# A change to a kernel

A Trainium2 kernel in raw Bass for eight cores. Each change is traced through the code before it is run; then its result is given, and at the end why.

## The inputs

From the reference program:

~~~python
kernel_name = 'mk_decoder_preln_d1_seqx_r8_2d7449'
~~~

The reference program's inputs, by name, type and shape, before any split over the cores:

~~~text
x: float32 [2, 256, 512]
ctx_4096: float32 [2, 512, 512]
L0_attn_norm_w: float32 [512]
L0_attn_in_proj_w: float32 [18560, 512]
L0_attn_conv_w: float32 [10240, 4]
L0_attn_conv_b: float32 [10240]
L0_attn_dt_bias: float32 [128]
L0_attn_A_log: float32 [128]
L0_attn_Dp: float32 [128]
L0_attn_gnorm_w: float32 [8192]
L0_attn_out_proj_w: float32 [512, 8192]
L0_xattn_x1_scale: float32 [1]
L0_xattn_x1_zp: float32 [1]
L0_xattn_x2_scale: float32 [1]
L0_xattn_x2_zp: float32 [1]
L0_ffn_W_up: float32 [512, 512]
L0_ffn_gate_w: float32 [4, 512]
L0_ffn_expert_bias: float32 [4]
L0_ffn_lora_A: float32 [4, 8, 512]
L0_ffn_lora_B: float32 [4, 512, 8]
~~~

## The kernel

This version passes the check below. Parts that the changes do not touch are left out, as marked.

~~~python
from contextlib import ExitStack
import numpy as np
import concourse.bass as bass
from concourse import mybir
P = 128
D_MODEL = 512
HALF = D_MODEL // 2
KT = D_MODEL // P
SEQS, SEQ = 2, 256
CORES = 8
OWN = SEQS * SEQ // CORES
WIN = SEQ
HIST = WIN - OWN
GROUPS = 8
LAST = GROUPS - 1
WARM_UP = 44
FIRST_WARM_UP = 56
GCH = 1024
PAIRS = GCH // P
BLOCK = GCH // 2
HB = 8
HD = 64
DUO = 4 * HD
DUOS = PAIRS // 2
# ... lines 25 to 28 left out
QRAW = 5
TAPS = 4
CONVS = 2 + PAIRS
EPS = 1e-5
EXPERTS, RANK = 4, 8
LORA = EXPERTS * RANK
NZ = LORA + EXPERTS
ROUND = float(2 ** 23)
MID = 128.0
# ... lines 38 to 43 left out
def past(eng, s, count):
    if count > 0:
        eng.wait_ge(s, count)
class Steps:
    def __init__(self, sem, names):
        self.sem, self.names, self.made = sem, list(names), 0
    def did(self, ins, name):
        assert self.names[self.made] == name, (self.names[self.made], name)
        self.made += 1
        ins.then_inc(self.sem, 1)
    def until(self, name):
        return self.sem, self.names.index(name) + 1
def decoder_program(nc, x_win, live_in, w_hid, w_bc, w_gate, w_dt, conv_tab, d_tab, gn_tab, nw_tab, dtb_tab,
                    alog_tab, w_out, ctx_in, w_up, w_z, lora_b, consts, acs_rows, out):
    with ExitStack() as stack:
        def sem(name):
            return stack.enter_context(nc.semaphore(name))
        top = [(nc.sbuf_base + 63) // 64 * 64]
        def put(name, shape, dt=F32, at=top):
            size = int(np.prod(shape[1:])) * (2 if dt == BF16 else 4)
            t = nc.alloc_sbuf_tensor_at(name, shape, dt, offset=at[0])
            at[0] += (size + 31) // 32 * 32
            return t
        ident = put("ident", [P, P])
        ident_bf = put("ident_bf", [P, P], BF16)
        pair = put("pair", [P, P])
# ... lines 70 to 79 left out
        gn_all = put("gn_all", [P, GROUPS, PAIRS])
        d_all = put("d_all", [P, GROUPS, HB])
        cst = put("cst", [P, 8])
# ... lines 83 to 97 left out
        eacs_col = put("eacs_col", [P, GROUPS, HB])
# ... lines 99 to 114 left out
        acc = put("acc", [OWN, D_MODEL], at=early)
        n_t = put("n_t", [OWN, D_MODEL], at=early)
        col = put("col", [OWN, D_MODEL], at=early)
        nrm = put("nrm", [OWN, D_MODEL], at=early)
        assert early[0] <= top[0]
        bc_raw = put("bc_raw", [P, 2, 2, D_MODEL])
        hid_raw = put("hid_raw", [P, HRAW, 4, D_MODEL])
        gate_raw = put("gate_raw", [P, QRAW, GCH])
        wo_raw = put("wo_raw", [P, QRAW, 2, D_MODEL])
        w_hi = put("w_hi", [P, WRING, D_MODEL], F32R)
        w_lo = put("w_lo", [P, WRING, D_MODEL], F32R)
# ... lines 126 to 131 left out
        hcf = put("hcf", [P, 2, DUOS, 2, 4 * HD])
        rows = put("rows", [P, 2, HB, OWN])
        dec = put("dec", [P, HB, OWN])
        mix = put("mix", [P, HB, OWN])
        skip = put("skip", [P, HB, OWN])
        thg = put("thg", [P, BLOCK])
        gate = put("gate", [P, BLOCK])
        y_old = put("y_old", [P, BLOCK])
        y_sum = put("y_sum", [P, BLOCK])
# ... lines 141 to 147 stand in the diff
        lvl2 = put("lvl2", [P, KT, D_MODEL], BF16)
# ... lines 149 to 166 stand in the diff
        hit = put("hit", [OWN, EXPERTS])
        turn = put("turn", [OWN, EXPERTS])
        zm = put("zm", [OWN, LORA])
        zm_t = put("zm_t", [LORA, OWN])
        res = put("res", [P, HALF])
# ... lines 172 to 174 left out
        ps_p = [bank("ps_p0"), bank("ps_p1")]
        ps_t = [bank("ps_t0"), bank("ps_t1")]
        ps_g, ps_s, ps_d, ps_o = bank("ps_g"), bank("ps_s"), bank("ps_d"), bank("ps_o")
# ... lines 178 to 191 left out
        stored = sem("stored")
        pool_pre = Steps(sem("pool_pre"), (
# ... lines 194 to 196 left out
        vec_pre = Steps(sem("vec_pre"), (
# ... lines 198 to 202 left out
        act_pre = Steps(sem("act_pre"), (
            "warm", "hf0", "hf1", "hhi0", "hhi1", "conv_half", "exp_a", "abs", "ex", "fex", "acs_twice", "eacs_twice"))
        pe_pre = Steps(sem("pe_pre"), ("turn_h0", "turn_h1", "dt", "tables"))
# ... lines 206 to 213 left out
        hcf_made = sem("hcf_made")
# ... lines 215 to 223 left out
        yold_made = sem("yold_made")
        ydiag_made = sem("ydiag_made")
        yold_scaled = sem("yold_scaled")
        ysum_made = sem("ysum_made")
        yg_made = sem("yg_made")
        gate_projected = sem("gate_projected")
        gate_tanh = sem("gate_tanh")
        gate_made = sem("gate_made")
        ssq_made = sem("ssq_made")
        ss_summed = sem("ss_summed")
        ss_kept = sem("ss_kept")
        rstd_made = sem("rstd_made")
        y_turned = sem("y_turned")
# ... lines 237 to 243 stand in the diff
        lvl2_made = sem("lvl2_made")
        pe_tail = Steps(sem("pe_tail"), ("col", "joined", "lvl1_turned", "row", "x", "n_turned", "z", "zm_turned",
                                         "ffn"))
# ... lines 247 to 254 stand in the diff
            return SLOTS * g + 1 + d
        def slots(body, start=0):
            for g in range(start, GROUPS + 2):
                for i in range(SLOTS):
                    body(g, i, SLOTS * g + i)
        def tiles_of(k):
            g, i = divmod(k, SLOTS)
            if not has(g):
# ... lines 263 to 270 left out
        def turn_bank(g, at):
            return ps_t[at % 2]
        DUO3, BC, DUO0, DUO1, YT, DUO2 = range(6)
        block = stack.enter_context(nc.Block())
        @block.sync
        def _(sp):
            def load_bc(g):
                past(sp, proj_made, slot(g - 2, -1) + 1)
                sp.dma_start(bc_raw[:, g % 2], w_bc[g]).then_inc(bc_in[g % 2], 16)
            def load_hid(g, half):
# ... lines 281 to 283 left out
                sp.dma_start(hid_raw[:, m % HRAW], w_hid[m]).then_inc(hid_in[m % HRAW], 16)
            def load_gate(g):
                first = 0 if g == 0 else KT * g + QRAW - KT
                for n in range(first, min(KT * (g + 1) + QRAW - KT, KT * GROUPS)):
                    past(sp, gate_projected, n - QRAW + 1)
                    sp.dma_start(gate_raw[:, n % QRAW], w_gate[n]).then_inc(gate_in[n % QRAW], 16)
            def load_wo(g):
                first = 0 if g == 0 else 4 * g + QRAW - 4
                for n in range(first, min(4 * (g + 1) + QRAW - 4, 4 * GROUPS)):
                    past(sp, out_made, n - QRAW + 1)
                    sp.dma_start(wo_raw[:, n % QRAW], w_out[n]).then_inc(wo_in[n % QRAW], 16)
            def load_rows(g):
                past(sp, diff_made, g - 1)
                for b in range(2):
                    src = acs_rows[2 * g + b:2 * g + b + 1].to_broadcast([OWN, HB, OWN])
                    sp.dma_start(rows[b * OWN:(b + 1) * OWN, g % 2], src).then_inc(rows_in[g % 2], 16)
            for b in range(2):
                sp.dma_start(xt[:, b], x_win[b * P:(b + 1) * P]).then_inc(x_in[b], 16)
            load_bc(0)
            sp.dma_start(wdt[:], w_dt).then_inc(wdt_in, 16)
# ... lines 304 to 310 left out
            sp.wait_ge(*vec_pre.until("acs_own"))
            sp.dma_start(acs_rows.rearrange("b h t -> (b h) t"), acs_h[:, HIST:WIN]).then_inc(rows_out, 16)
            sp.wait_ge(rows_out, 16)
            load_rows(0)
            load_rows(1)
            for g in range(1, GROUPS + 1):
                if has(g):
                    load_gate(g)
                if has(g + 1):
# ... lines 320 to 322 left out
                if has(g + 1):
                    load_bc(g + 1)
                    load_hid(g + 1, 1)
                    load_rows(g + 1)
                if g == 1:
                    sp.wait_ge(*pool_pre.until("residual"))
                    sp.dma_start(ctx_raw[:], ctx_in).then_inc(ctx_loaded, 16)
                if g == 4:
# ... lines 331 to 338 stand in the diff
            pool_pre.did(nc.gpsimd.memset(half_f[:], -0.5), "half")
            for ap, name in ((ident, "zero_ident"), (ident_bf, "zero_ident_bf"), (pair, "zero_pair")):
                pool_pre.did(nc.gpsimd.memset(ap[:], 0.0), name)
            pool_pre.did(nc.gpsimd.memset(upper[:], 1.0), "ones_upper")
            pool_pre.did(nc.gpsimd.memset(one_row[:], 1.0), "one_row")
# ... lines 344 to 347 left out
            for ap, name in ((ident, "ident"), (ident_bf, "ident_bf")):
                pool_pre.did(nc.gpsimd.affine_select(out=ap[:], in_=ap[:], compare_op=ALU.not_equal, fill=1.0, base=0,
                                                     pattern=[[-1, P]], channel_multiplier=1), name)
            for n, base in enumerate((0, OWN, -OWN)):
                pool_pre.did(nc.gpsimd.affine_select(out=pair[:], in_=pair[:], compare_op=ALU.not_equal, fill=1.0,
                                                     base=base, pattern=[[-1, P]], channel_multiplier=1), f"pair{n}")
                pool.wait_ge(*pool_pre.until(f"pair{n}"))
# ... lines 355 to 357 left out
            for b in range(2):
                own = slice(b * OWN, (b + 1) * OWN)
# ... lines 360 to 390 left out
            def skip_mixed(g):
                pool.wait_ge(dt_mixed, g + 1)
                pool.wait_ge(skip_made, g + 1)
                nc.gpsimd.tensor_tensor(mix[:], mix[:], skip[:], ALU.add).then_inc(mix_made, 1)
# ... lines 395 to 423 left out
            for n in range(2):
                pool.wait_ge(*vec_tail.until(f"var{n}"))
# ... lines 426 to 428 left out
        def _(act):
            act.dma_start(nw[:], nw_tab).then_inc(nw_in, 16)
            act.dma_start(live[:], live_in.to_broadcast([P, WIN])).then_inc(dt_tabs_in, 16)
# ... lines 432 to 447 left out
            for k in range(2):
                act_pre.did(nc.scalar.activation(h_f[:, k, :], ps_t[0][:, k * WIN:(k + 1) * WIN], ACT.Copy,
                                                 scale=nw[:, k:k + 1]), f"hf{k}")
# ... lines 451 to 461 left out
            def tap(g, i, k):
# ... lines 463 to 469 left out
                for c, at, to, n in parts:
                    ins = nc.scalar.activation(cacc[:, k % 2, to:to + n], src[:, at:at + n], ACT.Identity,
                                               bias=conv_all[:, g, c, TAPS:TAPS + 1],
                                               scale=conv_all[:, g, c, TAPS - 1:TAPS])
                ins.then_inc(tapped, 1)
            def tanh_conv(i, k):
                act.wait_ge(conved, 6 * (k + 1))
                n = WIN + OWN if i == 0 else 2 * WIN
                nc.scalar.activation(ps_p[k % 2][:, 0:n], cacc[:, k % 2, 0:n], ACT.Tanh).then_inc(conv_tanh, 1)
            def keep_cb_old(g):
                act.wait_ge(cb_made, g + 1)
                past(act, yold_made, g)
                nc.scalar.copy(cb_old[:].rearrange("j t i -> j (t i)"), ps_t[BC % 2][:, 0:2 * OWN]
                               ).then_inc(cb_old_made, 1)
            def decay(g):
                act.wait_ge(diff_made, g + 1)
                nc.scalar.activation(dec[:], dec[:], ACT.Relu, scale=-1.0).then_inc(fall_made, 1)
                act.wait_ge(fall_made, g + 1)
                nc.scalar.activation(dec[:], dec[:], ACT.Exp, scale=-1.0).then_inc(decay_made, 1)
            def tanh_gate(g):
                act.wait_ge(gate_projected, KT * (g + 1))
# ... lines 491 to 499 stand in the diff
                    act.wait_ge(ctx_loaded, 16)
                nc.scalar.activation(ctx_raw[:, k], ctx_raw[:, k], ACT.Relu, scale=inv[:, 1:2], bias=cst[:, 3:4]
                                     ).then_inc(ctx_scaled, 1)
            def context_levels(k):
                act.wait_ge(ctx_rounded, k + 1)
                nc.scalar.activation(lvl2[:, k], ctx_raw[:, k], ACT.Identity, bias=unround[:, 0:1]
                                     ).then_inc(lvl2_made, 1)
            def step_sizes():
                act.wait_ge(*pe_pre.until("dt"))
                act_pre.did(nc.scalar.activation(dt_abs[:], ps_o[:, 0:WIN], ACT.Abs, bias=dtb[:, 0:1]), "abs")
                act.wait_ge(*act_pre.until("abs"))
                act_pre.did(nc.scalar.activation(ex[:], dt_abs[:], ACT.Exp, scale=-1.0), "ex")
            def factors():
                act.wait_ge(*vec_pre.until("acs_own"))
                act_pre.did(nc.scalar.activation(fex[:], acs_h[:, 0:HIST], ACT.Exp, scale=-1.0,
                                                 bias=acs_h[:, HIST - 1:HIST]), "fex")
                own = acs_h[:, HIST:WIN].unsqueeze(1).to_broadcast([P, 2, OWN])
                act_pre.did(nc.scalar.activation(colsrc[:, 0], own, ACT.Copy), "acs_twice")
                act_pre.did(nc.scalar.activation(colsrc[:, 2], own, ACT.Exp), "eacs_twice")
            def step(g, i, k):
# ... lines 520 to 524 left out
                if k == 0:
                    for dst, src in ((gn_all, gn_tab), (cst, consts.to_broadcast([P, 8]))):
                        act.dma_start(dst[:], src).then_inc(late_tabs_in, 16)
                    for b in range(2):
                        act.dma_start(d_all[b * OWN:(b + 1) * OWN], d_tab[b:b + 1].to_broadcast([OWN, GROUPS, HB])
# ... lines 530 to 532 left out
                if i == 2 and has(g):
# ... lines 534 to 536 left out
                if i == 3 and has(g - 1):
# ... lines 538 to 540 left out
                if has(g):
                    tanh_conv(i, k)
                if i == (4 if g == LAST else 3) and has(g):
                    tanh_gate(g)
                if i == 3 and has(g) and g:
                    decay(g)
                if k == SLOTS:
                    decay(0)
                if k == 2:
                    factors()
# ... lines 551 to 564 stand in the diff
                nc.tensor.matmul(dst, hi, h_hi[:, k, :], start=first, stop=False)
                nc.tensor.matmul(dst, lo, h_hi[:, k, :], start=False, stop=False)
                return nc.tensor.matmul(dst, hi, h_lo[:, k, :], start=False, stop=last)
            def keep_warm(bank, n):
                for _ in range(n):
                    nc.tensor.matmul(bank[:, 0:P], ident_bf[:], ident_bf[:], start=True, stop=True)
            pe.wait_ge(*pool_pre.until("ident_bf"))
            keep_warm(ps_g, FIRST_WARM_UP)
            pe.wait_ge(*pool_pre.until("ident"))
            for b in range(2):
                pe.wait_ge(*vec_pre.until(f"hs{b}"))
                for k in range(KT):
                    at = (k % 2) * WIN + b * P
                    ins = nc.tensor.transpose(ps_t[k // 2][:, at:at + P], hs[:, b, k * P:(k + 1) * P], ident[:])
# ... lines 579 to 632 left out
            def turn_duo(g, d, at):
                k = slot(g, d)
                pe.wait_ge(silu_made, k + 1)
                if at == DUO3:
                    past(pe, yt_kept, g)
                    past(pe, hcf_made, DUOS * g + 1)
                elif at == DUO0:
                    past(pe, hcf_made, DUOS * g)
# ... lines 641 to 643 left out
                else:
                    pe.wait_ge(hcf_made, DUOS * g + 2)
                for c in range(2):
                    for t in range(2):
                        ins = nc.tensor.transpose(ps_t[at % 2][:, (2 * c + t) * P:(2 * c + t + 1) * P],
                                                  hid[:, k % 2, t, c * P:(c + 1) * P], ident[:])
                ins.then_inc(turned, 1)
# ... lines 651 to 657 stand in the diff
                    for b, part in enumerate(rows):
                        dst = ps_s[b * OWN:(b + 1) * OWN, at].rearrange("i (d c) -> i d c", c=DUO)
# ... lines 660 to 670 stand in the diff
                        own = slice(b * OWN, (b + 1) * OWN)
# ... lines 672 to 679 stand in the diff
                    n = KT * g + k
                    pe.wait_ge(gate_in[n % QRAW], 16 * (n // QRAW + 1))
                    for b in range(2):
                        ins = nc.tensor.matmul(ps_g[b * OWN:(b + 1) * OWN, :], h_f[:, k, HIST:WIN],
                                               gate_raw[:, n % QRAW, b * BLOCK:(b + 1) * BLOCK],
                                               start=(k == 0), stop=(k == KT - 1))
                    ins.then_inc(gate_projected, 1)
            def turn_y(g):
                pe.wait_ge(yg_made, g + 1)
                pe.wait_ge(hcf_made, DUOS * (g + 1) + (1 if has(g + 1) else 0))
# ... lines 690 to 704 stand in the diff
                                               wo_raw[:, n % QRAW, b, :], start=(s == 0), stop=(s == 3))
                    ins.then_inc(out_made, 1)
            def column_sums():
                pe.wait_ge(lvl2_made, KT)
                past(pe, silu_made, SLOTS * GROUPS)
                for k in range(KT):
                    ins = nc.tensor.matmul(ps_p[1][0:OWN, :], ones_bf[:], lvl2[:, k, :], start=(k == 0),
                                           stop=(k == KT - 1))
                pe_tail.did(ins, "col")
            def step(g, i, k):
                c = g - 1
                if k == 0:
                    project_steps()
                if has(g):
                    project(g, i, k)
                if i == 0:
# ... lines 721 to 742 stand in the diff
                        turn_duo(g, 0, DUO0)
                if i == 3:
                    if has(g):
                        project_gate(g)
                    if g == 0:
                        turn_duo(g, 0, DUO0)
# ... lines 749 to 765 stand in the diff
            keep_warm(ps_p[0], WARM_UP // 2)
            pe.wait_ge(out_added, GROUPS)
# ... lines 768 to 777 stand in the diff
                ins = nc.tensor.matmul(ps_t[1][0:OWN, 0:1], lvl1_t[:, k, :], ones_bf[:, 0:1], start=(k == 0),
                                       stop=(k == KT - 1))
            pe_tail.did(ins, "row")
            for k in range(KT):
                ins = nc.tensor.matmul(ps_g[0:OWN, :], lvl1_t[:, k, :], lvl2[:, k, :], start=(k == 0),
                                       stop=(k == KT - 1))
            pe_tail.did(ins, "x")
            keep_warm(ps_s, WARM_UP // 4)
            halves = [(slice(b * OWN, (b + 1) * OWN), slice(b * HALF, (b + 1) * HALF)) for b in range(2)]
            pe.wait_ge(*vec_tail.until("acc"))
            for to, c in halves:
                nc.tensor.matmul(ps_s[to, 0:HALF], ident[0:OWN, 0:OWN], acc[:, c], start=True, stop=False)
            keep_warm(ps_p[0], WARM_UP // 4)
            pe.wait_ge(*vec_tail.until("nrm"))
            for k in range(KT):
                ins = nc.tensor.transpose(ps_t[0][:, k * OWN:(k + 1) * OWN], nrm[:, k * P:(k + 1) * P],
                                          ident[0:OWN, 0:OWN])
            pe_tail.did(ins, "n_turned")
            pe.wait_ge(*act_tail.until("nt_kept"))
            pe.wait_ge(ffn_in, 48)
            for k in range(KT):
                ins = nc.tensor.matmul(ps_d[0:OWN, 0:NZ], n_tt[:, k, :], wz[:, k, :], start=(k == 0),
# ... lines 800 to 809 stand in the diff
            pe_tail.did(ins, "ffn")
        @block.vector
        def _(dve):
            def after(steps, name):
                dve.wait_ge(*steps.until(name))
            for b in range(2):
# ... lines 816 to 820 left out
                vec_pre.did(nc.vector.tensor_scalar(ms_e[:, b:b + 1], mv[:, b, 1:2], 1.0 + EPS, EPS * EPS, ALU.mult,
                                                    ALU.add), f"ms{b}")
            vec_pre.did(nc.vector.tensor_scalar_add(var_e[:], mv[:, 1, 1:2], EPS), "var")
            for b in range(2):
                after(pool_pre, f"scale{b}")
# ... lines 826 to 840 left out
            def conv(g, i, k):
                dve.wait_ge(tapped, k + 1)
                src = ps_p[k % 2]
                for j in range(1, TAPS):
                    for t in range(2):
# ... lines 846 to 854 left out
                        nc.vector.scalar_tensor_tensor(
                            out=dst, in0=seen, scalar=conv_all[:, g, c, TAPS - 1 - j:TAPS - j], in1=dst,
                            op0=ALU.mult, op1=ALU.add).then_inc(conved, 1)
            def silu(k):
# ... lines 859 to 861 left out
                if i == 0:
# ... lines 863 to 865 left out
                    for dst, a, z in parts:
                        ins = nc.vector.scalar_tensor_tensor(out=dst, in0=th[:, a:z], scalar=1.0,
                                                             in1=cacc[:, k % 2, a:z], op0=ALU.add, op1=ALU.mult)
                else:
# ... lines 870 to 873 left out
                    for to, at, n in low if i <= 2 else ((0, 0, WIN),):
                        ins = nc.vector.scalar_tensor_tensor(
# ... lines 876 to 878 left out
            def keep_hid(g, d, at):
                dve.wait_ge(turned, slot(g, d) + 1)
                past(dve, ydiag_made, g - 1)
                nc.vector.tensor_tensor(
                    hcf[:, g % 2, d].rearrange("t c (h p) -> t (c h) p", h=4),
                    ps_t[at % 2][:].rearrange("t (s p) -> t s p", s=8),
                    f_tab[:, g, d].rearrange("t c h -> t (c h)").unsqueeze(2).to_broadcast([P, 8, HD]), ALU.mult
                ).then_inc(hcf_made, 1)
            def keep_cb(g):
# ... lines 888 to 890 left out
                past(dve, cb_mixed, g)
                nc.vector.tensor_tensor(cb[:], ps_t[BC % 2][:, 2 * P:2 * P + OWN], causal[:], ALU.mult
                                        ).then_inc(cb_made, 1)
            def mix_cb(g):
                dve.wait_ge(decay_made, g + 1)
                dve.wait_ge(cb_made, g + 1)
                past(dve, ydiag_made, g)
                nc.vector.tensor_tensor(mix[:], dec[:], cb[:].unsqueeze(1).to_broadcast([P, HB, OWN]), ALU.mult
                                        ).then_inc(cb_mixed, 1)
            def outputs(g):
                dve.wait_ge(yold_made, g + 1)
                nc.vector.tensor_tensor(y_old[:].rearrange("i (h p) -> i h p", h=HB),
                                        ps_s[:].rearrange("i (h p) -> i h p", h=HB),
                                        eacs_col[:, g, :].unsqueeze(2).to_broadcast([P, HB, HD]), ALU.mult
                                        ).then_inc(yold_scaled, 1)
                dve.wait_ge(ydiag_made, g + 1)
                dve.wait_ge(yold_scaled, g + 1)
                nc.vector.tensor_tensor(y_sum[:], ps_d[:], y_old[:], ALU.add).then_inc(ysum_made, 1)
                dve.wait_ge(ysum_made, g + 1)
                dve.wait_ge(gate_made, g + 1)
# ... lines 911 to 916 stand in the diff
                if g == 0:
                    dve.wait_ge(late_tabs_in, 16 * 4)
                nc.vector.tensor_tensor(
                    y_t[:].rearrange("c s b i -> c (s b) i"), ps_t[YT % 2][:].rearrange("c (s i) -> c s i", s=8),
                    gn_all[:, g, :].unsqueeze(2).to_broadcast([P, 8, OWN]), ALU.mult).then_inc(yt_kept, 1)
            def silu_gate(g):
                dve.wait_ge(gate_tanh, g + 1)
                past(dve, yg_made, g)
                nc.vector.scalar_tensor_tensor(out=gate[:], in0=thg[:], scalar=1.0, in1=ps_g[:], op0=ALU.add,
                                               op1=ALU.mult).then_inc(gate_made, 1)
            def keep_squares(g):
                dve.wait_ge(ss_summed, g + 1)
                past(dve, rstd_made, g)
                nc.vector.tensor_scalar(ss_g[:], ps_d[:, 0:1], 1.0 / GCH, 4 * EPS, ALU.mult, ALU.add
                                        ).then_inc(ss_kept, 1)
            def add_out(g):
                dve.wait_ge(out_made, 4 * (g + 1))
                dve.wait_ge(rstd_made, g + 1)
                if g:
                    dve.wait_ge(out_added, g)
                else:
                    after(pool_pre, "residual")
                nc.vector.scalar_tensor_tensor(out=osum[:], in0=ps_o[:], scalar=rstd_g[:, 0:1], in1=osum[:],
                                               op0=ALU.mult, op1=ALU.add).then_inc(out_added, 1)
# ... lines 941 to 986 left out
            def tables():
                after(pe_pre, "tables")
                turned_f = [ps_s[:, j * P:(j + 1) * P].rearrange("t (g d h) -> t g d h", d=DUOS, h=4) for j in range(3)]
                vec_pre.did(nc.vector.tensor_copy(f_tab[:, :, :, 0, :], turned_f[0]), "tab_f0")
                for b in range(2):
                    duos = slice(2 * b, 2 * b + 2)
                    vec_pre.did(nc.vector.tensor_copy(f_tab[:, :, duos, 1, :], turned_f[1 + b][:, :, duos, :]),
                                f"tab_f{b + 1}")
                for j, (tab, src) in enumerate(((acs_col, ps_s[:, 3 * P:4 * P]), (dt_col, ps_d[:, 0:P]),
                                                (eacs_col, ps_d[:, P:2 * P]))):
                    for b in range(2):
                        own = slice(b * OWN, (b + 1) * OWN)
                        vec_pre.did(nc.vector.tensor_copy(
                            tab[own], src[own, :].rearrange("t (g b h) -> t g b h", b=2, h=HB)[:, :, b, :]),
                            f"tab_c{2 * j + b}")
                after(vec_pre, "tab_c5")
            def quant_scales():
# ... lines 1004 to 1009 stand in the diff
                after(scales, "s")
                scales.did(nc.vector.tensor_tensor(s12[:, 1:2], s12[:, 0:1], shift[:, 0:1], ALU.mult), "s_shift1")
                scales.did(nc.vector.tensor_tensor(s12[:, 2:3], s12[:, 0:1], shift[:, 1:2], ALU.mult), "s_shift2")
                after(scales, "s_shift2")
                scales.did(nc.vector.scalar_tensor_tensor(out=s12[:, 3:4], in0=s12[:, 1:2], scalar=float(D_MODEL),
                                                          in1=shift[:, 1:2], op0=ALU.mult, op1=ALU.mult), "s_both")
                for e in range(EXPERTS):
                    scales.did(nc.vector.memset(turn[:, e:e + 1], float(EXPERTS - e)), f"turn{e}")
                scales.did(nc.vector.memset(unround[:], -(ROUND + MID)), "unround")
                scales.did(nc.vector.memset(ones_bf[:], 1.0), "ones")
            def context_rounded(k):
                dve.wait_ge(ctx_scaled, k + 1)
                nc.vector.tensor_scalar(ctx_raw[:, k], ctx_raw[:, k], 255.0, ROUND, ALU.min, ALU.add
                                        ).then_inc(ctx_rounded, 1)
            def tail(ins, name):
                vec_tail.did(ins, name)
            def column_part():
                after(pe_tail, "col")
                tail(nc.vector.tensor_scalar(col[:], ps_p[1][0:OWN, :], s12[0:OWN, 1:2], s12[0:OWN, 3:4], ALU.mult,
                                             ALU.add), "col")
            def step(g, i, k):
                c = g - 1
                if k >= 1 and has((k - 1) // SLOTS):
                    silu(k - 1)
                if k == 0:
                    softplus_start()
# ... lines 1036 to 1048 stand in the diff
                if has(g):
                    conv(g, i, k)
                if k == 1:
                    softplus_log()
                if k == 2:
# ... lines 1054 to 1078 stand in the diff
                if i == 3 and has(g):
# ... lines 1080 to 1085 stand in the diff
                if i == 4:
                    if has(g):
                        keep_hid(g, 2, DUO2)
                    if 0 < g < LAST:
                        mix_cb(g)
            slots(step)
            def statistics(n, src):
                tail(nc.vector.bn_stats(stat2[:, n, :], src), f"stats{n}")
                after(vec_tail, f"stats{n}")
                tail(nc.vector.bn_aggr(mv2[:, n, :], stat2[:, n, :]), f"aggr{n}")
                after(vec_tail, f"aggr{n}")
                tail(nc.vector.tensor_scalar_add(var2[:, n:n + 1], mv2[:, n, 1:2], EPS), f"var{n}")
# ... lines 1098 to 1113 stand in the diff
            tail(nc.vector.tensor_scalar(rsum[:], ps_t[1][0:OWN, 0:1], s12[0:OWN, 2:3], None, ALU.mult), "rsum")
            after(vec_tail, "rsum")
            tail(nc.vector.tensor_scalar(acc[:], acc[:], rsum[:, 0:1], None, ALU.add), "acc_row")
            after(pe_tail, "x")
            after(vec_tail, "acc_row")
            tail(nc.vector.scalar_tensor_tensor(out=acc[:], in0=ps_g[0:OWN, :], scalar=s12[0:OWN, 0:1], in1=acc[:],
                                                op0=ALU.mult, op1=ALU.add), "acc")
            after(vec_tail, "acc")
            statistics(1, acc[:])
            tail(nc.vector.tensor_scalar(nrm[:], acc[:], mv2[:, 1, 0:1], rstd2[:, 1:2], ALU.subtract, ALU.mult), "nrm")
            after(pe_tail, "z")
            tail(nc.vector.tensor_tensor(logits[:], ps_d[0:OWN, LORA:NZ], cst[0:OWN, 4:8], ALU.add), "logits")
            after(vec_tail, "logits")
            tail(nc.vector.tensor_reduce(lmax[:], logits[:], AX_X, ALU.max), "lmax")
            after(vec_tail, "lmax")
            tail(nc.vector.scalar_tensor_tensor(out=hit[:], in0=logits[:], scalar=lmax[:, 0:1], in1=turn[:],
                                                op0=ALU.is_equal, op1=ALU.mult), "hit")
            after(vec_tail, "hit")
            tail(nc.vector.tensor_reduce(lmax[:], hit[:], AX_X, ALU.max), "first")
            after(vec_tail, "first")
            tail(nc.vector.tensor_scalar(hit[:], hit[:], lmax[:, 0:1], None, ALU.is_equal), "chosen")
# ... lines 1135 to 1139 left out
            tail(nc.vector.tensor_copy(zm_t[:], ps_t[1][0:LORA, 0:OWN]), "zm_t")
            after(pe_tail, "ffn")
            tail(nc.vector.tensor_copy(res[:], ps_s[:, 0:HALF]), "res")
# ... lines 1143 to 1180 left out
    for core in range(CORES):
        seq, part = divmod(core, SEQ // OWN)
        before = HIST - part * OWN
# ... lines 1184 to 1202 left out
~~~

## The check

Each version is built for the chip and then run in the instruction-level simulator with its race detector on. The run must end, and the outputs must be finite and agree with the reference within bounds. A version can fail by a data race, a semaphore race, a deadlock, NaN or inf, wrong values, a read of memory that it has not written, or a refusal by the build. The simulator fills memory that was never written with NaN and refuses most reads of bytes that still belong to an earlier tile.

## Change 1, to the kernel above

~~~diff
--- before.py
+++ after.py
@@ -141,7 +141,7 @@
         yg = put("yg", [P, BLOCK])
         ysq = put("ysq", [P, BLOCK])
         y_t = put("y_t", [P, 4, 2, OWN])
-        ssq = put("ssq", [P, 1])
+        ssq = put("ssq", [P, 2])
         ss_g = put("ss_g", [P, 1])
         rstd_g = put("rstd_g", [P, 1])
         osum = put("osum", [P, D_MODEL])
@@ -149,18 +149,17 @@
         wz = put("wz", [P, KT, NZ])
         lb = put("lb", [LORA, D_MODEL])
         ones_bf = put("ones_bf", [P, OWN], BF16)
-        inv = put("inv", [P, 2])
+        inv = put("inv", [P, 3])
         shift = put("shift", [P, 2])
         s12 = put("s12", [P, 4])
         unround = put("unround", [P, 1])
-        lvl1 = put("lvl1", [OWN, D_MODEL], BF16)
         lvl1_t = put("lvl1_t", [P, KT, OWN], BF16)
         rsum = put("rsum", [OWN, 1])
         stat2 = put("stat2", [OWN, 2, 6])
         mv2 = put("mv2", [OWN, 2, 2])
         var2 = put("var2", [OWN, 2])
         rstd2 = put("rstd2", [OWN, 2])
-        aff = put("aff", [OWN, 2])
+        aff = put("aff", [OWN, 3])
         n_tt = put("n_tt", [P, KT, OWN])
         logits = put("logits", [OWN, EXPERTS])
         lmax = put("lmax", [OWN, 1])
@@ -237,7 +236,7 @@
         yt_kept = sem("yt_kept")
         out_made = sem("out_made")
         out_added = sem("out_added")
-        scales = Steps(sem("scales"), ("inv0", "inv1", "shift0", "shift1", "s", "s_shift1", "s_shift2", "s_both",
+        scales = Steps(sem("scales"), ("inv0", "inv1", "ninv0", "shift0", "shift1", "s", "s_shift1", "s_shift2", "s_both",
                                        "turn0", "turn1", "turn2", "turn3", "unround", "ones"))
         ctx_scaled = sem("ctx_scaled")
         ctx_rounded = sem("ctx_rounded")
@@ -247,8 +246,8 @@
         act_tail = Steps(sem("act_tail"), ("acc", "affine", "lvl1_kept", "nt_kept"))
         pool_tail = Steps(sem("pool_tail"), ("rstd0", "rstd1"))
         vec_tail = Steps(sem("vec_tail"), (
-            "col", "stats0", "aggr0", "var0", "aff0", "aff1", "aff2", "clamped", "lvl1", "acc_col", "rsum", "acc_row",
-            "acc", "stats1", "aggr1", "var1", "nrm", "logits", "lmax", "hit", "first", "chosen", "zm", "zm_t", "res"))
+            "stats0", "aggr0", "var0", "naff", "aff0", "aff1", "col", "lvl1", "acc_col", "rsum", "acc_row", "acc",
+            "stats1", "aggr1", "var1", "nrm", "logits", "lmax", "hit", "first", "chosen", "zm", "zm_t", "res"))
         def has(g):
             return 0 <= g < GROUPS
         def slot(g, d):
@@ -331,8 +330,7 @@
                     for dst, src in ((wup, w_up), (wz, w_z), (lb, lora_b)):
                         sp.dma_start(dst[:], src).then_inc(ffn_in, 16)
             sp.wait_ge(*vec_tail.until("res"))
-            for b in range(2):
-                sp.dma_start(out[:, b * HALF:(b + 1) * HALF], res[b * OWN:(b + 1) * OWN]).then_inc(stored, 16)
+            sp.dma_start(out[:, 0:HALF], res[0:OWN]).then_inc(stored, 16)
             sp.wait_ge(stored, 32)
         @block.gpsimd
         def _(pool):
@@ -491,9 +489,12 @@
                 past(act, gate_made, g)
                 nc.scalar.activation(thg[:], ps_g[:], ACT.Tanh, scale=0.5).then_inc(gate_tanh, 1)
             def squares(g):
-                act.wait_ge(yg_made, g + 1)
-                past(act, ss_summed, g)
-                nc.scalar.activation(ysq[:], yg[:], ACT.Square, accum_out=ssq[:]).then_inc(ssq_made, 1)
+                for j in range(2 if g == LAST else 1):
+                    act.wait_ge(yg_made, g + 1 + j)
+                    past(act, ss_summed, g)
+                    c = slice(j * DUO, (j + 1) * DUO) if g == LAST else slice(0, BLOCK)
+                    nc.scalar.activation(ysq[:, c], yg[:, c], ACT.Square, accum_out=ssq[:, j:j + 1]
+                                         ).then_inc(ssq_made, 1)
             def context_scaled(k):
                 if k == 0:
                     act.wait_ge(*scales.until("ones"))
@@ -551,14 +552,16 @@
             slots(step)
             act.wait_ge(*vec_tail.until("stats0"))
             act_tail.did(nc.scalar.copy(acc[:], ps_p[0][0:OWN, :]), "acc")
-            act.wait_ge(*vec_tail.until("aff2"))
-            act_tail.did(nc.scalar.activation(n_t[:], ps_p[0][0:OWN, :], ACT.Identity, scale=aff[:, 0:1],
+            act.wait_ge(*vec_tail.until("aff1"))
+            act_tail.did(nc.scalar.activation(n_t[:], ps_p[0][0:OWN, :], ACT.Relu, scale=aff[:, 0:1],
                                               bias=aff[:, 1:2]), "affine")
             act.wait_ge(*pe_tail.until("lvl1_turned"))
-            act_tail.did(nc.scalar.copy(lvl1_t[:].rearrange("d k t -> d (k t)"),
-                                        ps_t[0][:, 0:KT * OWN // 2].bitcast(BF16)), "lvl1_kept")
+            act_tail.did(nc.scalar.activation(lvl1_t[:].rearrange("d k t -> d (k t)"), ps_t[0][:, 0:KT * OWN],
+                                              ACT.Identity, bias=unround[:, 0:1]), "lvl1_kept")
             act.wait_ge(*pe_tail.until("n_turned"))
             act_tail.did(nc.scalar.copy(n_tt[:].rearrange("d k t -> d (k t)"), ps_t[0][:, 0:KT * OWN]), "nt_kept")
+            act.wait_ge(*vec_tail.until("res"))
+            act.dma_start(out[:, HALF:D_MODEL], res[OWN:P]).then_inc(stored, 16)
         @block.tensor
         def _(pe):
             def three(dst, hi, lo, k, first, last):
@@ -651,7 +654,7 @@
             def from_old(g, duos=(0, 1)):
                 pe.wait_ge(cb_old_made, g + 1)
                 pe.wait_ge(hcf_made, DUOS * g + 2 + duos[-1] + 1)
-                past(pe, yold_scaled, g)
+                past(pe, yold_scaled, g + duos[0])
                 n = len(duos) * DUO
                 at = slice(duos[0] * DUO, duos[0] * DUO + n)
                 for t, rows in ((0, (slice(0, P),) * 2), (1, (slice(OWN, P), slice(0, OWN)))):
@@ -660,11 +663,10 @@
                         ins = nc.tensor.matmul(dst, cb_old[part, t, :],
                                                hcf[part, g % 2, 2 * b + duos[0]:2 * b + duos[-1] + 1, t, :],
                                                start=(t == 0), stop=(t == 1))
-                if duos[-1] == 1:
-                    ins.then_inc(yold_made, 1)
+                ins.then_inc(yold_made, 1)
             def among_own(g, heads=range(HB)):
                 pe.wait_ge(mix_made, g + 1)
-                past(pe, ysum_made, g)
+                past(pe, ysum_made, g + heads[0] // 4)
                 past(pe, ss_kept, g if g == LAST else g - 1)
                 for h in heads:
                     for b in range(2):
@@ -672,8 +674,7 @@
                         ins = nc.tensor.matmul(ps_d[own, h * HD:(h + 1) * HD], mix[own, h, :],
                                                hcf[own, g % 2, 2 * b + h // 4, 1, (h % 4) * HD:(h % 4 + 1) * HD],
                                                start=True, stop=True)
-                if heads[-1] == HB - 1:
-                    ins.then_inc(ydiag_made, 1)
+                ins.then_inc(ydiag_made, 1)
             def project_gate(g):
                 past(pe, gate_made, g)
                 for k in range(KT):
@@ -690,15 +691,26 @@
                 for s in range(4):
                     ins = nc.tensor.transpose(ps_t[YT % 2][:, s * P:(s + 1) * P], yg[:, s * P:(s + 1) * P], ident[:])
                 ins.then_inc(y_turned, 1)
+            def turn_last_y(j):
+                pe.wait_ge(yg_made, LAST + 1 + j)
+                pe.wait_ge(hcf_made, DUOS * LAST + 3)
+                past(pe, yt_kept, LAST + j)
+                for s in (2 * j, 2 * j + 1):
+                    ins = nc.tensor.transpose(ps_t[1][:, s * P:(s + 1) * P], yg[:, s * P:(s + 1) * P], ident[:])
+                ins.then_inc(y_turned, 1)
             def sum_squares(g):
-                pe.wait_ge(ssq_made, g + 1)
-                pe.wait_ge(ysum_made, g + 1)
-                nc.tensor.matmul(ps_d[:, 0:1], pair[:], ssq[:], start=True, stop=True).then_inc(ss_summed, 1)
+                halves = 2 if g == LAST else 1
+                pe.wait_ge(ssq_made, g + halves)
+                pe.wait_ge(ysum_made, g + halves)
+                for j in range(halves):
+                    ins = nc.tensor.matmul(ps_d[:, 0:1], pair[:], ssq[:, j:j + 1], start=(j == 0),
+                                           stop=(j == halves - 1))
+                ins.then_inc(ss_summed, 1)
             def project_out(g, parts=range(4)):
-                pe.wait_ge(yt_kept, g + 1)
                 past(pe, out_added, g)
                 for s in parts:
                     n = 4 * g + s
+                    pe.wait_ge(yt_kept, g + 1 + (s // 2 if g == LAST else 0))
                     pe.wait_ge(wo_in[n % QRAW], 16 * (n // QRAW + 1))
                     for b in range(2):
                         ins = nc.tensor.matmul(ps_o[b * OWN:(b + 1) * OWN, :], y_t[:, s, b, :],
@@ -721,22 +733,26 @@
                     if has(g - 2) and g - 2 < LAST - 1:
                         sum_squares(g - 2)
                         project_out(g - 2)
-                    if g - 2 == LAST:
-                        project_out(LAST, range(1))
-                        sum_squares(LAST)
-                        project_out(LAST, range(1, 4))
                     if has(c):
                         turn_duo(c, 3, DUO3)
+                    if c == LAST:
+                        keep_warm(ps_p[0], WARM_UP // 4)
+                        from_old(LAST, (1,))
+                        among_own(LAST, range(HB // 2, HB))
+                        turn_last_y(0)
+                        project_out(LAST, range(1))
+                        turn_last_y(1)
+                        project_out(LAST, range(1, 2))
+                        sum_squares(LAST)
+                        project_out(LAST, range(2, 4))
+                        column_sums()
                 if i == 1:
-                    if has(c):
-                        from_old(c, (1,) if c == LAST else (0, 1))
-                        among_own(c, range(HB // 2, HB) if c == LAST else range(HB))
+                    if has(c) and c < LAST:
+                        from_old(c)
+                        among_own(c)
                     if has(g) and g:
                         products_bc(g)
                 if i == 2:
-                    if c == LAST:
-                        column_sums()
-                        keep_warm(ps_p[0], WARM_UP // 4)
                     if g == 0:
                         products_bc(g)
                     elif has(g):
@@ -749,17 +765,16 @@
                         turn_tables()
                     if has(g):
                         turn_duo(g, 1, DUO1)
-                    if has(c):
+                    if has(c) and c < LAST:
                         turn_y(c)
-                    if c == LAST:
-                        keep_warm(ps_p[0], WARM_UP // 4)
                 if i == 4:
                     if g == LAST:
                         sum_squares(c)
+                        project_out(c, range(2))
                     if has(g):
                         turn_duo(g, 2, DUO2)
                     if g == LAST:
-                        project_out(c)
+                        project_out(c, range(2, 4))
                         from_old(g, (0,))
                         among_own(g, range(HB // 2))
             slots(step)
@@ -768,10 +783,9 @@
             pe_tail.did(nc.tensor.matmul(ps_p[0][0:OWN, :], pair[:, 0:OWN], osum[:], start=True, stop=True), "joined")
             keep_warm(ps_s, WARM_UP * 3 // 2)
             pe.wait_ge(*vec_tail.until("lvl1"))
-            turned_bf = ps_t[0][:, 0:KT * OWN // 2].bitcast(BF16)
             for k in range(KT):
-                ins = nc.tensor.transpose(turned_bf[:, k * OWN:(k + 1) * OWN], lvl1[:, k * P:(k + 1) * P],
-                                          ident_bf[0:OWN, 0:OWN])
+                ins = nc.tensor.transpose(ps_t[0][:, k * OWN:(k + 1) * OWN], n_t[:, k * P:(k + 1) * P],
+                                          ident[0:OWN, 0:OWN])
             pe_tail.did(ins, "lvl1_turned")
             pe.wait_ge(*act_tail.until("lvl1_kept"))
             for k in range(KT):
@@ -800,10 +814,11 @@
                                        stop=(k == KT - 1))
             pe_tail.did(ins, "z")
             for k in range(KT):
+                if k == KT - 1:
+                    pe.wait_ge(*vec_tail.until("zm"))
+                    pe_tail.did(nc.tensor.transpose(ps_t[1][0:LORA, 0:OWN], zm[:], ident[0:OWN, 0:OWN]), "zm_turned")
                 for to, c in halves:
                     nc.tensor.matmul(ps_s[to, 0:HALF], n_tt[:, k, :], wup[:, k, c], start=False, stop=False)
-            pe.wait_ge(*vec_tail.until("zm"))
-            pe_tail.did(nc.tensor.transpose(ps_t[1][0:LORA, 0:OWN], zm[:], ident[0:OWN, 0:OWN]), "zm_turned")
             pe.wait_ge(*vec_tail.until("zm_t"))
             for to, c in halves:
                 ins = nc.tensor.matmul(ps_s[to, 0:HALF], zm_t[:], lb[:, c], start=False, stop=True)
@@ -911,6 +926,31 @@
                 past(dve, y_turned, g)
                 past(dve, ssq_made, g)
                 nc.vector.tensor_tensor(yg[:], y_sum[:], gate[:], ALU.mult).then_inc(yg_made, 1)
+            def last_old(j):
+                dve.wait_ge(yold_made, LAST + 1 + j)
+                c, h = slice(j * DUO, (j + 1) * DUO), slice(4 * j, 4 * j + 4)
+                nc.vector.tensor_tensor(y_old[:, c].rearrange("i (h p) -> i h p", h=4),
+                                        ps_s[:, c].rearrange("i (h p) -> i h p", h=4),
+                                        eacs_col[:, LAST, h].unsqueeze(2).to_broadcast([P, 4, HD]), ALU.mult
+                                        ).then_inc(yold_scaled, 1)
+            def last_sum(j):
+                c = slice(j * DUO, (j + 1) * DUO)
+                dve.wait_ge(ydiag_made, LAST + 1 + j)
+                dve.wait_ge(yold_scaled, LAST + 1 + j)
+                nc.vector.tensor_tensor(y_sum[:, c], ps_d[:, c], y_old[:, c], ALU.add).then_inc(ysum_made, 1)
+                dve.wait_ge(ysum_made, LAST + 1 + j)
+                dve.wait_ge(gate_made, LAST + 1)
+                dve.wait_ge(y_turned, LAST)
+                dve.wait_ge(ssq_made, LAST)
+                nc.vector.tensor_tensor(yg[:, c], y_sum[:, c], gate[:, c], ALU.mult).then_inc(yg_made, 1)
+            def keep_last_y(j):
+                dve.wait_ge(y_turned, LAST + 1 + j)
+                dve.wait_ge(out_made, 4 * LAST)
+                nc.vector.tensor_tensor(
+                    y_t[:, 2 * j:2 * j + 2].rearrange("c s b i -> c (s b) i"),
+                    ps_t[1][:, j * DUO:(j + 1) * DUO].rearrange("c (s i) -> c s i", s=4),
+                    gn_all[:, LAST, 4 * j:4 * j + 4].unsqueeze(2).to_broadcast([P, 4, OWN]), ALU.mult
+                ).then_inc(yt_kept, 1)
             def keep_y(g):
                 dve.wait_ge(y_turned, g + 1)
                 past(dve, out_made, 4 * g)
@@ -1004,6 +1044,8 @@
                 dve.wait_ge(late_tabs_in, 16 * 4)
                 scales.did(nc.vector.reciprocal(inv[:, 0:1], cst[:, 0:1]), "inv0")
                 scales.did(nc.vector.reciprocal(inv[:, 1:2], cst[:, 2:3]), "inv1")
+                after(scales, "inv0")
+                scales.did(nc.vector.tensor_scalar_mul(inv[:, 2:3], inv[:, 0:1], -1.0), "ninv0")
                 scales.did(nc.vector.tensor_scalar(shift[:, 0:1], cst[:, 1:2], -1.0, MID, ALU.mult, ALU.add), "shift0")
                 scales.did(nc.vector.tensor_scalar(shift[:, 1:2], cst[:, 3:4], -1.0, MID, ALU.mult, ALU.add), "shift1")
                 scales.did(nc.vector.tensor_tensor(s12[:, 0:1], cst[:, 0:1], cst[:, 2:3], ALU.mult), "s")
@@ -1036,13 +1078,11 @@
                 if k == 3:
                     factors()
                 if i == 4:
-                    if c == LAST:
-                        keep_y(c)
                     if g == LAST:
                         mix_cb(g)
                     elif has(g):
                         silu_gate(g)
-                    if has(c) and c < LAST:
+                    if has(c) and c < LAST - 1:
                         keep_y(c)
                     if g == LAST:
                         keep_squares(c)
@@ -1054,25 +1094,32 @@
                     keep_cb(g)
                     softplus_end()
                 if i == 0:
-                    if has(g - 2) and g - 2 != LAST - 1:
+                    if has(g - 2) and g - 2 < LAST - 1:
                         keep_squares(g - 2)
-                    if has(c):
+                    if has(c) and c < LAST:
                         keep_hid(c, 3, DUO3)
                     if c == LAST:
                         silu_gate(c)
+                        last_old(0)
+                        keep_hid(c, 3, DUO3)
+                        last_sum(0)
+                        last_old(1)
+                        keep_last_y(0)
+                        last_sum(1)
                         add_out(LAST - 1)
+                        keep_last_y(1)
+                        keep_squares(LAST)
+                        add_out(LAST)
                     if c == 0:
                         mix_cb(c)
                         quant_scales()
                 if i == 1:
                     if has(g) and g:
                         keep_cb(g)
-                    if g - 2 == LAST:
-                        column_part()
-                    if has(g - 2) and g - 2 != LAST - 1:
+                    if has(g - 2) and g - 2 < LAST - 1:
                         add_out(g - 2)
                 if i == 2:
-                    if has(c):
+                    if has(c) and c < LAST:
                         outputs(c)
                     if has(g) and g > 0:
                         keep_hid(g, 0, DUO0)
@@ -1080,6 +1127,8 @@
                     if g == 0:
                         tables()
                         keep_hid(g, 0, DUO0)
+                    if g == LAST:
+                        keep_y(c)
                     keep_hid(g, 1, DUO1)
                     if 1 <= g <= KT:
                         context_rounded(g - 1)
@@ -1098,16 +1147,14 @@
                 after(pool_tail, f"rstd{n}")
             after(pe_tail, "joined")
             statistics(0, ps_p[0][0:OWN, :])
+            tail(nc.vector.tensor_tensor(aff[:, 2:3], rstd2[:, 0:1], inv[0:OWN, 2:3], ALU.mult), "naff")
             tail(nc.vector.tensor_tensor(aff[:, 0:1], rstd2[:, 0:1], inv[0:OWN, 0:1], ALU.mult), "aff0")
-            after(vec_tail, "aff0")
-            tail(nc.vector.scalar_tensor_tensor(out=aff[:, 1:2], in0=mv2[:, 0, 0:1], scalar=-1.0, in1=aff[:, 0:1],
-                                                op0=ALU.mult, op1=ALU.mult), "aff1")
-            after(vec_tail, "aff1")
-            tail(nc.vector.tensor_tensor(aff[:, 1:2], aff[:, 1:2], cst[0:OWN, 1:2], ALU.add), "aff2")
+            after(vec_tail, "naff")
+            tail(nc.vector.scalar_tensor_tensor(out=aff[:, 1:2], in0=mv2[:, 0, 0:1], scalar=aff[:, 2:3],
+                                                in1=cst[0:OWN, 1:2], op0=ALU.mult, op1=ALU.add), "aff1")
+            column_part()
             after(act_tail, "affine")
-            tail(nc.vector.tensor_scalar(n_t[:], n_t[:], 0.0, 255.0, ALU.max, ALU.min), "clamped")
-            after(vec_tail, "clamped")
-            tail(nc.vector.tensor_scalar(lvl1[:], n_t[:], ROUND, -(ROUND + MID), ALU.add, ALU.add), "lvl1")
+            tail(nc.vector.tensor_scalar(n_t[:], n_t[:], ROUND, ROUND + 255.0, ALU.add, ALU.min), "lvl1")
             after(act_tail, "acc")
             tail(nc.vector.tensor_tensor(acc[:], acc[:], col[:], ALU.add), "acc_col")
             after(pe_tail, "row")
~~~

### Trace

1. Hunks in order.
 - `ssq` becomes [P,2], `inv` [P,3], `aff` [OWN,3]; `lvl1` is removed.
 - `scales` gains "ninv0"; `vec_tail` is reordered with "naff", and loses "aff2" and "clamped".
 - The store is split: SP stores the left half, Activation the right half, both on `stored`.
 - `squares(LAST)` runs in two halves.
 - Activation tail: `n_t` by Relu; `lvl1_t` by Identity with bias `unround`.
 - PE: `from_old` and `among_own` increment per call; `turn_last_y`, a two-matmul `sum_squares`, and per-half `project_out` waits are new; the steps at g=7 and g=8 are rearranged.
 - PE tail: fp32 transposes of `n_t`; the `zm` transpose moves before the last k.
 - DVE: `last_old`, `last_sum`, `keep_last_y` are new; `step` is reordered; tail changes.

2. Space. `lvl1` frees 1024 bytes; the widened tiles stay within their 32-byte padding. Nothing grows.

3. `scales` order: inv0, inv1, ninv0, shift0, shift1, s. The code emits inv0, inv1, `after(scales, "inv0")`, ninv0, shift0, and so on. The assertion in `did` is met.

4. `vec_tail` names: stats0, aggr0, var0, naff, aff0, aff1, col, lvl1, acc_col, rsum. Emission: `statistics(0)`, the rstd wait inside that helper, naff, aff0, aff1, `column_part()` (col), lvl1, acc_col, rsum, acc_row, acc. It matches. Is `aff0` complete when Activation reads it? Activation waits for aff1, a count of 6. DVE is a strict FIFO, and aff1's count cannot be reached without the aff0 increment, since each contributes one. `acc_col` reads `col` after act "acc" alone; lvl1 lies between, and the printed `after(act_tail, "acc")` names only Activation. Is the col-to-acc_col edge covered? The old order had col many waits earlier: `after(vec_tail, "aff0")` implied it. Now the last `vec_tail` wait by DVE is naff (4), before col. Activation's "acc" waits for stats0, and "affine" waits for aff1 (6), not col (7). So acc_col reads `col[:]` with no wait on DVE's own col increment; lvl1 is one intervening instruction.

5. Does the passing code contain the same kind of edge? Does a DVE read after a DVE write, with an instruction between and no wait, occur elsewhere? In `last_sum`, ysum is waited for explicitly; `conv` has its waits partly left out. In the old tail, `after(vec_tail, "clamped")` preceded lvl1, and col was long before it. In `quant_scales`, "s" is waited before its reader, while `s_shift1` and `shift1` are covered by `after(scales,"s_shift2")`. So the printed kernel waits for every same-engine RAW edge. The Trainium skill's VectorE page says that DRAIN does not make a same-engine read-after-write safe, and that one intervening op removed the staleness it measured. Is there an indirect wait? PE's "lvl1_turned" follows a wait for lvl1 (8), which exceeds col (7), but acc_col precedes any DVE wait on PE's "row". `after(act_tail, "acc")` is met after stats0 only. `after(act_tail, "affine")` comes after col in program order, yet Activation waits only for aff1. Nothing observes col.

6. The same edge for lvl1: its input `n_t` comes from Activation "affine", which is waited for. `column_part` reads `ps_p[1]` after "col" and `s12`; the `scales` wait was made much earlier by Activation's "ones" and by DVE through `ctx_scaled`. That closes.

7. Last-group counters. `yold_made`: groups 0–6 give 7, LAST's halves 8 and 9; `last_old(j)` waits 8+j. `ydiag_made` is the same. `from_old(LAST,(0,))` needs `yold_scaled` 7, and the second half needs 8, supplied by `last_old(0)`. `among_own` second: `ysum_made` ≥ 8, from `last_sum(0)`. The second half writes the `ps_s` bank while DVE reads it? `last_old(0)` finishes first through yold_scaled 8, and `last_old(1)` waits 9. `ps_d` goes likewise through ysum 8.

8. Deadlock walk at g=8, i=0. PE: `turn_duo(7,3)` waits `yt_kept` ≥ 7 (given by `keep_y(6)` at g=7, i=3) and `hcf_made` 29. DVE: silu, `silu_gate(7)`, `last_old(0)` (needs the first half, issued at g=7, i=4), `keep_hid(7,3)` (turned), `last_sum(0)`, `last_old(1)`. PE `from_old` second waits `hcf_made` 14+2+2=32, from `keep_hid(7,3)`; then `among_own`. DVE's `last_old(1)` needs yold 9. PE `turn_last_y(0)`: yg 8, hcf 31, `yt_kept` 7. DVE `keep_last_y(0)` needs y_turned 8 and out_made 28; PE issued `project_out(6)` at g=7, i=4. `last_sum(1)` writes the other half of `yg`, columns disjoint from the first half that PE reads.
 PE `project_out(7, range(1))` waits `out_added` 7, which `add_out(6)` gives after `last_sum(1)`; `last_sum(1)` needs ydiag 9, already issued. PE `turn_last_y(1)`: yg 9 and `yt_kept` 8. `keep_last_y(1)`: y_turned 9. `sum_squares(7)`: ssq 9, ysum 9. `keep_squares(7)` waits for ss_summed 8, then `add_out(7)` waits for out_made 32. No cycle appears.

9. Bank conflicts there. `turn_last_y(1)` writes `ps_t[1]` only after `yt_kept` 8, when the DVE read ended. DUO3 uses `ps_t[0]`. `keep_warm(ps_p[0])` in g=8, i=0 writes the bank that slot 46 used; k=47 uses `ps_p[1]`. Slot 46's tanh lands in `ps_p[0]` and its silu may read `th`; `turn_duo(7,3)` waits `silu_made` at its own slot 46+... With DUO3 d=3, slot(7,3)=42+1+3=46, so the wait is 47 and silu(46) is done. `column_sums` waits silu 48: DVE does silu(47) at k=48 first. Closed.

10. `keep_y(6)` at g=7, i=3, before `keep_hid(7,1)`: PE turns duo 1, then `turn_y(6)` at i=3. DVE waits y_turned 7; PE's `turn_y` needs hcf 29, which `keep_hid(7,0)` at i=2 supplies. `turn_y` writes `ps_t[0]` and DUO1 `ps_t[1]`. DUO2 at i=4 writes bank `ps_t[1]` after hcf 30. Fine.

11. Squares. Activation's `squares(7)` needs `ss_summed` 7, and its call site is partly left out. `sum_squares(6)` at g=7, i=4 precedes `among_own(7)`, which waits `ss_kept` 7 from DVE's `keep_squares(6)` in i=4. DVE's `mix_cb(7)` precedes it. Closed. `rstd` is on the printed `rstd_made` count.

12. Numerics. n_t+ROUND clipped to ROUND+255 is exact at 2^23 spacing; subtracting ROUND+MID after the transpose gives integers in [-128,127], exact in bf16. `unround` is [P,1]. aff1 = mean·(-rstd·inv)+zero point, as before. The `zm` wait moves earlier: DVE's zm does not need PE "ffn"; `pe_tail` order z, zm_turned, ffn holds. `ident[0:OWN,0:OWN]` is the right size.

13. Stores: SP waits `stored` 32, to which both queues contribute 16; 32 is reached only when both are done, so only the full count is used. Activation waits for "res".

14. Forecast. Steps 7 to 13 close. Step 4 leaves one unordered pair on every schedule: `col` written by `tensor_scalar` and read by acc_col without a completion wait. A detector that requires a semaphore between dependent instructions on one engine, as the printed waits such as `after(vec_tail, "rsum")` suggest, would report a data race on `col`.

Verdict before the run: it fails with a data race (chance of passing: 24 in 100).

### Result

The version failed with a data race.

~~~text
RaceCondition: Single-core race (core 0)
READ(col_98) without proper synchronization with prior op WRITE(col_98) which is DVE instruction #514, but this READ is only synchronized with DVE instructions through #513.
Prior Instruction I-4392 : DVE TensorScalarPtr wait:S[pe_tail]>=1 out=[dt.float32@col_98_set:[[512, 64], [1, 512]]] in=[dt.float32@ps_p1_set:[[512, 64], [1, 512]], dt.float32@s12_134_set+1:[[4, 64], [1, 1]], dt.float32@s12_134_set+3:[[4, 64], [1, 1]]] op0=AluOpType.mult reverse0=False op1=AluOpType.add reverse1=False apply_transpose=False is_tensor_scalar_addr=False is_scalar_tensor_tensor=False is_tensor_tensor_scan=False negate_second_output=False  update:S[vec_tail]++1
Current Instruction I-4396 : DVE TensorTensor wait:S[act_tail]>=1 out=[dt.float32@acc_96_set:[[512, 64], [1, 512]]] in=[dt.float32@acc_96_set:[[512, 64], [1, 512]], dt.float32@col_98_set:[[512, 64], [1, 512]]] op=AluOpType.add  update:S[vec_tail]++1
~~~

## Trying a fix

Step 4 found this fault: the READ of `col_98` by I-4396 is `acc_col`, and the WRITE, DVE #514, is `column_part()`. The wait on `affine` reaches only `aff1`, so #513 is the last ordered instruction. A wait for `col` is missing.

~~~diff
--- before.py
+++ after.py
@@ -1157,4 +1157,5 @@
             tail(nc.vector.tensor_scalar(n_t[:], n_t[:], ROUND, ROUND + 255.0, ALU.add, ALU.min), "lvl1")
             after(act_tail, "acc")
+            after(vec_tail, "col")
             tail(nc.vector.tensor_tensor(acc[:], acc[:], col[:], ALU.add), "acc_col")
             after(pe_tail, "row")
~~~

The Vector engine now waits for count 7 on `vec_tail`, which the write of `col` supplies, before `acc_col` reads it. Both writer and wait stand in program order on one engine and `column_part()` waits only for PE's `col`, so no cycle arises; no count or tile changes. The other printed tail reads have their waits. The remaining risk is a second race in the rearranged last group, whose call sites are partly left out. Chance of passing: 86 in 100.

The patched version passed the check.

The pass confirms that the added wait orders `acc_col` after `col` and that no second fault or deadlock shows in the simulator; it was not run on a chip. The patch cures the fault, since DVE now waits for the write's completion. It gives up only the chance for `acc_col` to start before that completion, and no part of the change. No other printed place needs mending. The passing run tested the change's hunks together, none alone.

## Why change 1 failed

The rule comes from the message: a read on the same engine also needs a wait whose count covers the write, or an explicit drain between the two. Before the change `col` was the first name in `vec_tail`, so `after(vec_tail, f"stats{n}")` already waited past its count; the move of `column_part()` into the tail dropped that cover.

On a chip, the Trainium skill's VectorE page reports stale reads for consecutive DVE ops and says that one intervening op removes them. Here lvl1 intervenes, so harm is unlikely; this was not run.

The trace in hindsight. The forecast was right, by the cause step 4 states.

Step 8, "14+2+2=32": the sum is 18, and `DUOS` is 4, so the wait is 28+2+1+1 = 32.

Step 9, "slot(7,3)=42+1+3=46": `SLOTS` is left out, but ten convs, likely two a slot, imply 5. That gives slot 39, a wait of 40, and column sums at silu 40, not 48. The last slot to use `ps_p[0]` is then 38, not 46. The bank conclusion still holds, since the wait of 40 covers every slot.

Step 11 rested partly on left-out call sites. The patched version, which adds one wait, settles the doubts of steps 7 to 13 for the simulator only.

To carry over. When an instruction moves later on its engine, check which counted wait used to cover its result, and whether a wait between the new place and each reader still reaches its count, including a reader on the same engine.
